# A change to a kernel

A Trainium2 kernel in raw Bass. Each change is traced through the code before it is run; then its result is given, and at the end why.

## The inputs

From the reference program:

~~~python
kernel_name = 'mk_gps_d1_gnn_r8_a2d5f0'
~~~

The reference program's inputs, by name, type and shape:

~~~text
x: float32 [1250, 512]
src: int32 [20000]
dst: int32 [20000]
L0_gnn_W1: float32 [512, 512]
L0_gnn_b1: float32 [512]
L0_gnn_W2: float32 [512, 512]
L0_gnn_b2: float32 [512]
L0_mix_Wq: float32 [512, 512]
L0_mix_Wk: float32 [512, 512]
L0_mix_Wv: float32 [512, 512]
L0_mix_W1: float32 [512, 512]
L0_mix_W2: float32 [512, 512]
L0_ffn_gate_weight: float32 [1, 512, 8]
L0_ffn_experts: float32 [8, 512, 512]
~~~

## The kernel

This version passes the check below. Parts that the changes do not touch are left out, as marked.

~~~python
from contextlib import ExitStack
import numpy as np
import concourse.bass as bass
from concourse import mybir
ALU = mybir.AluOpType
ACT = mybir.ActivationFunctionType
F32 = mybir.dt.float32
F32R = mybir.dt.float32r
BF16 = mybir.dt.bfloat16
F16 = mybir.dt.float16
I32 = mybir.dt.int32
I16 = mybir.dt.int16
# ... lines 13 to 16 left out
N, D, E = 1250, 512, 20000
NE, TOPK = 8, 1250 // 8
TT = 125
NT = N // TT
C = D // 128
ET = 125
NE_T = E // ET
W = 17
VISITS = [20, 10, 8, 7] + [6] * 3 + [5] * 5 + [4] * 17 + [3] * 45
NB = len(VISITS)
NV = sum(VISITS)
# ... lines 28 to 37 stand in the diff
ON_DVE = (0, 1, 2, 3, 5, 8)
LN_EPS, CLIP_EPS, SINKHORN = 1e-5, 1e-6, 8
SLOT = 128
REST = 32
QUADS = NT - 1
# ... lines 43 to 56 left out
TP = NE_T // 2
# ... lines 58 to 60 left out
KB = 1024
def psum_plan():
    uses, filled, readers, turn = {}, [0] * 8, [[] for _ in range(8)], {}
    def use(name, banks, *read_by):
        k = turn.get(banks, 0)
        turn[banks] = k + 1
        b = banks[k % len(banks)]
        uses[name] = (b, filled[b] + 1, readers[b])
        filled[b] += 1
        readers[b] = list(read_by)
    low, high = (0, 1, 2, 3), (4, 5, 6, 7)
# ... lines 72 to 85 stand in the diff
            use("kmb", (7,), ("k_shift", NT))
    for c in range(C):
        use(f"tt{c}", low, ("th_ready", c + 1), ("tl_ready", c + 1))
    use("ranks", (5,), ("tiles_step", 3))
# ... lines 90 to 101 stand in the diff
    for i in range(NT + 1):
# ... lines 103 to 145 left out
def block_columns():
    edges = [min(W * b, N) for b in range(NB + 1)]
# ... lines 148 to 157 left out
    return edges, column
# ... lines 159 to 173 stand in the diff
        if count:
            found.append((unit, n, range(v, v + count)))
# ... lines 176 to 187 left out
def gps_block(nc, x_in, src_t, dst_t, rows_in, gW1T, gb1, gW2T, gb2, WqT, WkT, Wv, mW1, mW2T,
              gate_w, experts, out):
    plan = psum_plan()
    scratch = nc.dram_tensor("scratch", [N + 1, 2 * D], F32).ap()
    with ExitStack() as ctx:
# ... lines 193 to 199 stand in the diff
            off = areas[area][0]
            areas[area][0] += size + (-size) % 32
            assert areas[area][0] <= areas[area][1], (name, areas[area])
            return at(name, shape, dt, off / KB)
        def sem(name):
            return ctx.enter_context(nc.semaphore(name))
# ... lines 206 to 211 left out
        XNH, XNL = pair("XN", [128, NT, D], 60, 20)
# ... lines 213 to 215 left out
        TH, TL = pair("T", [128, C, D], 109)
# ... lines 217 to 219 left out
        W1H, W1L = pair("W1", [128, C, D], 125)
        VPH, VPL = pair("VP", [128, C, D], 125)
        AL = at("AL", [128, NT, N], I8, 125)
        W2H, W2L = pair("W2", [128, C, D], 141)
        WVH, WVL = pair("WV", [128, C, D], 141)
        WQH, WQL = pair("WQ", [128, C, D], 173)
        G1H, G1L = pair("G1", [128, C, D], 173)
        MPH, MPL = pair("MP", [128, C, D], 157)
        G2H, G2L = pair("G2", [128, C, D], 157)
        WKH, WKL = pair("WK", [128, C, D], 173)
# ... lines 230 to 236 stand in the diff
        ZH = at("ZH", [128, C, N], F32R, 137.25)
# ... lines 238 to 240 left out
        YT = at("YT", [128, 2, C, TT + 3], F32, 157.5)
# ... lines 242 to 257 left out
        first = small("first", [128, NV], F32, "p")
        left = small("left", [128, 2, NB], F32, "p")
        ESUM = small("ESUM", [128, D], F32, "p")
        ident = small("ident", [128, 128], F32, "a")
        onesr = small("onesr", [128, 128], F32R, "a")
        ones = onesr[:].bitcast(F32)
# ... lines 264 to 278 left out
        over = small("over", [128, 1], F32, "a")
# ... lines 280 to 287 left out
        rsum = small("rsum", [128, 2, NT], F32, "a")
# ... lines 289 to 300 stand in the diff
        s10 = small("s10", [128, 2, NT], F32, "c")
# ... lines 302 to 318 left out
        before = small("before", [128, NE, NT + 1], BF16, "c")
# ... lines 320 to 335 left out
        gate = small("gate", [128, 3, NT], BF16, "c")
# ... lines 337 to 345 left out
        PSUM = ctx.enter_context(nc.psum_tensor("ps", [128, 8 * 512], F32))
        PS = [PSUM[:, 512 * b:512 * (b + 1)] for b in range(8)]
        def view(name, chunks=C):
# ... lines 349 to 357 stand in the diff
            "k_stored kmax_step diag_ready rmax_ready q_exp q_ready k_shift k_exp eh_ready el_ready "
            "esum_step krs_ready e_used vph_ready vpl_ready th_ready tl_ready cph_ready "
# ... lines 360 to 366 stand in the diff
        scattered = [sem(f"scattered{s}") for s in range(4)]
        again = [sem(f"again{s}") for s in range(AGAIN)]
        again_used = [sem(f"again_used{s}") for s in range(AGAIN)]
# ... lines 370 to 377 stand in the diff
        def lo_of(name, c):
            if (name, c) in by_dve:
                return done["w_lo_dve"], by_dve.index((name, c)) + 1
            return done["w_lo_pool"], by_pool.index((name, c)) + 1
# ... lines 382 to 385 left out
        def reads(eng, name):
            eng.wait_ge(full[plan[name][0]], plan[name][1])
# ... lines 388 to 404 left out
        def _(sp):
            def rows(w):
                return w.rearrange("(c p) f -> p c f", p=128)
            def tiles(a, i, n=1):
                return a[TT * i:TT * (i + n), :].rearrange("(i p) f -> p i f", p=TT)
            def load_x(part):
                lo, hi = PARTS[part]
# ... lines 412 to 432 stand in the diff
                    sp.wait_ge(*lo_of(last, c))
                load_weight(name, w)
                if name == "wq":
                    sp.wait_ge(done["esum_step"], NT)
# ... lines 437 to 439 left out
                        sp.dma_start(X[p], tiles(x_in, 0, NT)[p]).then_inc(loads["x_again"], 16)
# ... lines 441 to 452 left out
                    sp.dma_start(tiles(rows_kept, i)[p, :, D:2 * D], X[p, i:i + 1, :]).then_inc(done["st_scratch"], 16)
# ... lines 454 to 456 left out
                    sp.dma_start(tiles(rows_kept, i)[p, :, 0:D], Y[p, i:i + 1, :]).then_inc(done["st_scratch"], 16)
# ... lines 458 to 482 left out
        def _(pool):
            count = [0]
            def link(ins):
                count[0] += 1
                ins.then_inc(done["pool_chain"], 1)
                pool.wait_ge(done["pool_chain"], count[0])
# ... lines 489 to 499 left out
            def split_lo(name, c):
                raw, hi, lo = splits[name]
                pool.wait_ge(*hi_of(name, c))
                nc.gpsimd.tensor_tensor(lo[:, c, :], raw[:, c, :], hi[:, c, :].bitcast(F32),
                                        ALU.subtract).then_inc(done["w_lo_pool"], 1)
            def rest_of_x(i):
# ... lines 506 to 511 stand in the diff
            split_lo("wk", 1)
            split_lo("wk", 2)
# ... lines 514 to 526 stand in the diff
                o = COLUMN[1, s]
                ins = nc.gpsimd.iota(first[:, o:o + n], [[W * NT, n]], base=W * NT, channel_multiplier=0,
                                     allow_small_or_imprecise_dtypes=True)
                if s + 1 < VISITS[1]:
# ... lines 531 to 536 stand in the diff
            link(nc.gpsimd.tensor_tensor(fold[:], ident[:, 0:NE], ident[:, REST:REST + NE], ALU.add))
# ... lines 538 to 543 stand in the diff
# ... lines 544 to 586 left out
        def _(pe):
            def opens(name):
                for what, value in plan[name][2]:
                    pe.wait_ge(done[what], value)
                return PS[plan[name][0]]
            def closes(name, ins):
                ins.then_inc(full[plan[name][0]], 1)
            def visits(unit, n):
                for v in VISITS_AT.get((unit, n), ()):
                    b, s = ORDER[v]
                    g = b // SIDE
                    if s == 0 and b % SIDE == 0:
                        if g < 2:
                            opens(f"adj{4 + g}")
                        else:
                            pe.wait_ge(done["adj_hi"], g - 1)
                    o = NT * (EDGES[b] - EDGES[SIDE * g])
                    pe.wait_ge(done["marked"], v + 1)
                    pe.matmul(PS[4 + g % 2][0:TT, o:o + width(b)], hot_s(v)[:, 0:TT], hot_d(v, width(b)), start=(s == 0),
                              stop=(s == VISITS[b] - 1), skip_group_check=True).then_inc(done["visited"], 1)
# ... lines 607 to 617 left out
            def product(name, ps, stationary, moving, **kw):
                closes(name, terms(ps, stationary, moving, **kw))
            def block_of(t, f, w=128, off=0):
                return lambda c: t[:, c, f * w + off:(f + 1) * w + off]
            def tile_of(t, i):
                return lambda c: t[:, i, c, 0:TT]
            def rows_of(t):
                return lambda c: t[:, c, :]
# ... lines 626 to 628 left out
            def warm(n):
# ... lines 630 to 636 stand in the diff
                ps = view(f"xt{i}")
                for c in range(C):
                    mm = pe.transpose(ps[:, c, 0:TT], XF[0:TT, i, 128 * c:128 * (c + 1)], ident[0:TT, 0:TT])
# ... lines 640 to 655 stand in the diff
                    turn_x(i + 2)
            def peak_rows():
                pe.wait_ge(done["diag_ready"], 1)
# ... lines 659 to 672 stand in the diff
                    opens("kmt")
# ... lines 674 to 676 left out
            def tile_ranks():
                pe.wait_ge(done["tiles_step"], 1)
                ps = opens("ranks")[0:TP, 0:2 * NB].rearrange("p (h b) -> p h b", h=2)
                for h in range(2):
                    pe.matmul(ps, tri[0:TP, 0:TP], touch[0:TP, h:h + 1, :].broadcast_to([TP, 2, NB]), start=(h == 0), stop=False,
                              skip_group_check=True)
                closes("ranks", pe.matmul(ps[:, 1, :], ident[0:TP, 0:TP], touch[0:TP, 0, :], start=False, stop=True,
                                          skip_group_check=True))
            def chosen_tiles():
                pe.wait_ge(done["tiles_step"], 3)
# ... lines 687 to 691 left out
                for h in range(2):
# ... lines 693 to 730 stand in the diff
# ... lines 731 to 733 left out
            def mix(i):
# ... lines 735 to 738 left out
                if i == 0:
                    pe.wait_ge(done["cpl_ready"], C)
# ... lines 741 to 752 stand in the diff
# ... lines 753 to 830 left out
            def last_logits():
# ... lines 832 to 836 left out
                closes("last", mm)
# ... lines 838 to 852 stand in the diff
# ... lines 853 to 999 left out
        def _(act):
            def copy(o, i, **kw):
# ... lines 1002 to 1008 stand in the diff
            def ps_of(name):
                return PS[plan[name][0]]
# ... lines 1011 to 1026 left out
                                     scale=rstd[0:TT, 2, i:i + 1]).then_inc(done["xf_act"], 1)
# ... lines 1028 to 1043 stand in the diff
            store_k(1)
# ... lines 1045 to 1055 left out
            round_x(3)
# ... lines 1057 to 1077 stand in the diff
            round_x(6)
# ... lines 1079 to 1084 left out
            def round_exp(i):
                act.wait_ge(done["k_exp"], i + 1)
                if i >= 4:
# ... lines 1088 to 1101 stand in the diff
            act.wait_ge(done["esum_step"], NT)
            for c in range(C):
                reads(act, f"tt{c}")
                copy(TH[:, c, :], ps_of(f"tt{c}")[:]).then_inc(done["th_ready"], 1)
            stored = [0]
            def groups_ending(unit, first=0, last=24):
                for n in range(first, last):
                    for v in VISITS_AT.get((unit, n), ()):
                        b, s = ORDER[v]
                        if s == VISITS[b] - 1 and (b % SIDE == SIDE - 1 or b == NB - 1):
                            store_counts(b // SIDE, v)
            def store_counts(g, v):
# ... lines 1114 to 1116 left out
# ... lines 1117 to 1126 stand in the diff
                    reads(act, f"xq{i - 2}")
# ... lines 1128 to 1134 stand in the diff
                groups_ending(f"q{i}")
# ... lines 1136 to 1171 left out
            def copy_end(name, n):
                reads(act, name)
                if n == 0:
                    act.wait_ge(done["lq_ready"], NT - 2)
                h = slice(C // 2 * n, C // 2 * (n + 1))
                copy(YT[:, (NT - 1) % 2, h, 0:TT], view(name)[:, 0:C // 2, 0:TT]).then_inc(done["yt_ready"], 1)
# ... lines 1178 to 1184 stand in the diff
# ... lines 1185 to 1227 left out
        def _(dve):
            V = nc.vector
            count = [0]
            def link(ins):
                count[0] += 1
                ins.then_inc(done["dve_chain"], 1)
                dve.wait_ge(done["dve_chain"], count[0])
            def after(name, value):
                dve.wait_ge(done[name], value)
            def ps_of(name):
                return PS[plan[name][0]]
# ... lines 1239 to 1275 left out
            def split_lo(name, c):
                raw, hi, lo = splits[name]
                dve.wait_ge(*hi_of(name, c))
                V.tensor_tensor(lo[:, c, :], raw[:, c, :], hi[:, c, :].bitcast(F32), ALU.subtract).then_inc(done["w_lo_dve"], 1)
# ... lines 1280 to 1290 left out
            def edges_of_tiles():
# ... lines 1292 to 1313 stand in the diff
# ... lines 1314 to 1327 left out
            peak(5)
# ... lines 1329 to 1338 stand in the diff
                link(V.tensor_scalar(a, src, float(TT // 2), 1.0 / TT, ALU.subtract, ALU.mult))
# ... lines 1340 to 1348 left out
                V.scalar_tensor_tensor(keys[0:TP, 2], a, 1.0, keys[0:TP, 1], ALU.add, ALU.subtract).then_inc(done["tiles_step"], 1)
# ... lines 1350 to 1354 left out
                dve.sem_inc(done["tiles_step"], 1)
            def choose_tiles():
# ... lines 1357 to 1369 left out
                dve.sem_inc(done["tiles_step"], 1)
            def tiles_left():
                link(V.tensor_tensor(left[0:TP], left[0:TP], touch[0:TP], ALU.mult))
                V.tensor_reduce(over[0:TP, 0:1], left[0:TP].rearrange("p h b -> p (h b)"), AX, ALU.add).then_inc(done["tiles_step"], 1)
# ... lines 1374 to 1382 stand in the diff
                after("k_stored", i + 1)
                V.tensor_tensor(K[0:TT, i, :], K[0:TT, i, :], ps_of("kmb")[0:TT, :], ALU.subtract).then_inc(done["k_shift"], 1)
# ... lines 1385 to 1387 left out
            def add_exp(i):
# ... lines 1389 to 1391 left out
                else:
                    after("esum_step", i)
                    ins = V.tensor_tensor(ESUM[0:TT, :], ESUM[0:TT, :], K[0:TT, i, :], ALU.add)
                ins.then_inc(done["esum_step"], 1)
            reads(dve, "kmt")
            link(V.tensor_reduce(kmt[:], view("kmt")[:, :, 0:TT], AX, ALU.max))
# ... lines 1398 to 1414 stand in the diff
                if i + 2 < NT:
# ... lines 1416 to 1418 left out
# ... lines 1419 to 1426 stand in the diff
            add_exp(NT - 1)
# ... lines 1428 to 1436 stand in the diff
                V.tensor_scalar(krs[:, 1, :], krs[:, 0, :], float(D) ** -0.5, None, ALU.mult).then_inc(done["krs_ready"], 1)
            def context_left(c):
                after("cph_ready", c + 1)
                V.scalar_tensor_tensor(CPL[:, c, :], ps_of(f"cp{c}")[:], krs[:, 1, c:c + 1], CPH[:, c, :].bitcast(F32),
                                       ALU.mult, ALU.subtract).then_inc(done["cpl_ready"], 1)
            marked = [0]
            def mark_next(n=1):
                for _, _, vs in CHUNKS_OF_VISITS[marked[0]:marked[0] + n]:
                    for v in vs:
                        b, s = ORDER[v]
                        c = COLUMN[b, s]
                        if v == 0:
                            after("home_ready", 1)
                            after("place_key", 1)
                        if v == IN_A:
                            reads(dve, f"cp{C - 1}")
                        if slot_free(v):
                            after("visited", slot_free(v))
                        V.tensor_scalar(hot_d(v, width(b)), places[0:ET, 0:width(b)], PLACES[0:ET, c:c + 1], None, ALU.is_equal)
                        V.tensor_scalar(hot_s(v), iota[0:ET, :], HOME[0:ET, c:c + 1], None, ALU.is_equal).then_inc(done["marked"], 1)
                marked[0] += n
# ... lines 1458 to 1467 left out
            def add_mix(i):
                reads(dve, f"xq{i}")
                if i == 0:
                    dve.wait_ge(loads["x_again"], 16 * len(CUTS))
# ... lines 1472 to 1494 stand in the diff
# ... lines 1495 to 1520 left out
            def h2_left(i):
                after("h2h_ready", i + 1)
                V.tensor_tensor(H2L[0:TT, i, :], ps_of(f"h2_{i}")[0:TT, :], H2H[0:TT, i, :].bitcast(F32), ALU.subtract).then_inc(done["h2l_ready"], 1)
            dve.wait_ge(loads["b1"], 16)
            for i in range(NT):
                add_bias(1, i)
# ... lines 1527 to 1533 stand in the diff
# ... lines 1534 to 1589 left out
            def expert_left(e, n):
                after("exp_hi", e + 1)
                half = slice(C // 2 * n, C // 2 * (n + 1))
                ins = V.tensor_tensor(WEL[e][:, half, :], RAW_E[e][:, half, :], WEH[e][:, half, :].bitcast(F32),
# ... lines 1594 to 1596 left out
            def first_left():
                dve.wait_ge(done["st_out"], 16 * len(CUTS) * NT)
                dve.wait_ge(done["st_scratch"], 16 * KEPT)
                for o, part in zip(LEFT_0, (slice(0, 2), slice(2, 3), slice(3, 4))):
                    ins = V.tensor_tensor(o[:], RAW_E[0][:, part, :], WEH[0][:, part, :].bitcast(F32), ALU.subtract)
# ... lines 1602 to 1617 left out
            for i in range(NT - 1):
# ... lines 1619 to 1628 left out
                if i in (5, 6):
# ... lines 1630 to 1635 stand in the diff
            for h in (slice(0, D // 2), slice(D // 2, D)):
# ... lines 1637 to 1642 left out
# ... lines 1643 to 1649 stand in the diff
            link(V.tensor_scalar(r, v, 1.5, g, ALU.add, ALU.mult))
            reads(dve, "last")
            link(V.scalar_tensor_tensor(last8[t, 0, :], gate_sum[t], away[t, i:i + 1], ps_of("last")[t, 0:NE], ALU.mult, ALU.add))
            V.tensor_scalar(P8[t, i, :], last8[t, 0, :], r, CLIP_EPS, ALU.mult, ALU.max)
            reads(dve, "logits")
            link(V.tensor_scalar(P8[t, 0:i, :], ps_of("logits")[t, 0:i * NE].rearrange("p (i e) -> p i e", e=NE), CLIP_EPS, None, ALU.max))
# ... lines 1656 to 1733 left out
            V.tensor_scalar(idx_half[u], ps[:, column(0)], 1.0, 2.0, ALU.max, ALU.mult).then_inc(done["from_ready"], 1)
            V.tensor_scalar(idx[u, 0, :], ps, 1.0, None, ALU.max).then_inc(done["from_ready"], 1)
            link(V.tensor_scalar(tokv[u, 2, :], ps, 0.0, 8192.0, ALU.is_equal, ALU.mult))
            V.scalar_tensor_tensor(idx[u, 1, :], ps, -1.0, tokv[u, 2, :], ALU.add, ALU.add).then_inc(done["idx_ready"], 1)
# ... lines 1738 to 1818 left out
~~~

## The check

Each version is built for the chip and then run in the instruction-level simulator with its race detector on. The run must end, and the outputs must be finite and agree with the reference within bounds. A version can fail by a data race, a semaphore race, a deadlock, NaN or inf, wrong values, a read of memory that it has not written, or a refusal by the build. The simulator fills memory that was never written with NaN and refuses most reads of bytes that still belong to an earlier tile. The race detector takes semaphore waits and drains, with what follows from them, as order. Queue order serves between TensorE's matmuls and transposes, except in the row-tile case below; on another engine it does not order a compute instruction's write after an earlier compute instruction's read, whatever the distance. It also counts as data races, when nothing orders them, two engines on one PSUM bank and 32-partition quadrant, reads included; two matmuls from different row tiles of one tiling mode into one bank and quadrant; and two Pool instructions in which different Q7 cores both read or both write the same 16 partitions, the cores being counted from each operand's start partition. A wait on an engine's compute instruction covers its earlier compute instructions. Most reads of SBUF or PSUM bytes last written under another tensor's name are refused, padding included.

## Change 1, to the kernel above

~~~diff
--- before.py
+++ after.py
@@ -28,10 +28,11 @@
 SIDE = 3
 NG = -(-NB // SIDE)
 HOTW = SIDE * W * NT
+MIX_BANKS, VALUE_BANKS = (6, 2, 7, 3), (6, 7, 0, 1)
 RING_A, RING_B = 6, 16
 AGAIN = 2
 WHOLE = 1.5 * 2.0 ** 23
-WARM, WARMER = 12, 8
+WARM = 9
 CHUNKS = [(0, 416), (416, 832), (832, N)]
 PARTS = [(0, 1), (1, 2), (2, 3), (3, 5), (5, 8), (8, NT)]
 ON_ACT = (4, 6, 7, 9)
@@ -72,14 +73,15 @@
     def turned(i):
         if i < NT:
             use(f"xt{i}", high, ("xth_ready", i + 1), ("xtl_ready", i + 1))
+    for c, b in enumerate(MIX_BANKS):
+        use(f"mp{c}", (b,), ("mph_ready", c + 1), ("mpl_ready", c + 1))
     turned(0)
     turned(1)
-    use("gsums", (3,), ("gsum_ready", 1))
     for i in range(NT):
         use(f"k{i}", low, ("k_stored", i + 1), ("kmax_step", i + 1))
         turned(i + 2)
     for c in range(C):
-        use(f"mp{c}", (4, 5, 6), ("mph_ready", c + 1), ("mpl_ready", c + 1))
+        use(f"vp{c}", (4, 5, 6), ("vph_ready", c + 1), ("vpl_ready", c + 1))
         if c == 0:
             use("kmt", (7,), ("diag_ready", 1))
         if c == 1:
@@ -90,12 +92,9 @@
     use("homes", (6,), ("home_ready", 1))
     use("keys", (5,), ("place_key", 1))
     use("flag", (7,), ("flag_ready", 1))
-    for c in range(C):
-        use(f"vp{c}", (6, 7), ("vph_ready", c + 1), ("vpl_ready", c + 1))
-        if c == 0:
-            use("ks", (5,), ("krs_ready", 1))
-    for c in range(C):
-        use(f"cp{c}", low, ("cph_ready", c + 1), ("cpl_ready", c + 1))
+    use("ks", (5,), ("krs_ready", 1))
+    for c, b in enumerate(VALUE_BANKS):
+        use(f"cp{c}", (b,), ("cph_ready", c + 1), ("cpl_ready", c + 1))
     for b in (4, 5):
         uses[f"adj{b}"] = (b, None, readers[b])
         readers[b] = [("adj_hi", NG)]
@@ -159,15 +158,14 @@
 EDGES, COLUMN = block_columns()
 ORDER = [(b, s) for b in range(NB) for s in range(VISITS[b])]
 def visits_in_products():
-    spots = [("vp0", 6, 3)]
-    for u in ("vp1", "vp2", "vp3", "cp0", "cp1", "cp2", "cp3"):
-        spots += [(u, n, 3) for n in (0, 6)]
+    spots = [("cp", n, 3) for n in range(0, 48, 6)]
     for i in range(NT + 1):
         if i < NT:
             spots += [(f"q{i}", 0, 4), (f"q{i}", 6, 4 if i % 4 == 1 else 3)]
         if i:
             spots += [(f"x{i - 1}", n, 3 if n == 12 else 4) for n in (0, 6, 12, 18)]
-    spots += [(f"h{i}", 6, 3) for i in range(NT)]
+    for i in range(NT - 1):
+        spots += [(f"h{i}", 0, 2), (f"h{i}", 6, 3)]
     found, v = [], 0
     for unit, n, count in spots:
         count = min(count, NV - v)
@@ -193,7 +191,7 @@
         base = nc.sbuf_base + (-nc.sbuf_base) % 32
         def at(name, shape, dt, off):
             return nc.alloc_sbuf_tensor_at(name, shape, dt, offset=base + int(off * KB))
-        areas = {"a": [197 * KB, int(207.8 * KB)], "p": [125 * KB, 135 * KB], "k": [120 * KB, 125 * KB],
+        areas = {"a": [197 * KB, int(207.8 * KB)], "p": [100 * KB, 106 * KB], "k": [120 * KB, 125 * KB],
                  "c": [int(161.5 * KB), 173 * KB], "m": [int(189.5 * KB), 197 * KB]}
         def small(name, shape, dt, area):
             size = int(np.prod(shape[1:])) * mybir.dt.size(dt)
@@ -230,7 +228,7 @@
         EH, EL = pair("E", [128, 4, D], 173)
         CPH, CPL = pair("CP", [128, C, D], 141)
         diag = at("diag", [128, C, 128], F32R, 173)
-        RAW_K = at("RAW_K", [128, C, D], F32, 157)
+        RAW_K = at("RAW_K", [128, C, D], F32, 92)
         RAW_2 = at("RAW_2", [128, C, D], F32, 165)
         RAW_A = at("RAW_A", [128, C, D], F32, 189)
         RAW_G2 = at("RAW_G2", [128, C, D], F32, 109)
@@ -289,12 +287,11 @@
         kmt = small("kmt", [128, C], F32, "a")
         krs = small("krs", [128, 2, C], F32, "a")
         flag = small("flag", [128, 1], I32, "a")
-        gw1 = small("gw1", [128, C, NE], F32, "a")
         gate_sum = small("gate_sum", [128, NE], F32, "a")
         gw = small("gw", [128, C, NE], F32, "c")
         gw32 = small("gw32", [128, C, REST], F32, "c")
         fold = small("fold", [128, NE], F32, "c")
-        LQ = small("LQ", [128, 2, TT], F32, "c")
+        LQ = small("LQ", [128, 2, TT + 1], F32, "c")
         P8 = small("P8", [128, NT, NE], F32, "c")
         last8 = small("last8", [128, 2, NE], F32, "c")
         s8 = small("s8", [128, 2, NE], F32, "c")
@@ -349,9 +346,10 @@
             return PS[plan[name][0]].rearrange("p (c t) -> p c t", c=chunks)
         full = [sem(f"bank_full{b}") for b in range(8)]
         ld_x = [sem(f"ld_x{p}") for p in range(len(PARTS))]
-        ld_wk = [sem(f"ld_wk{c}") for c in range(C)]
-        loads = {n: sem(f"ld_{n}") for n in ("edges", "w1", "w2", "wq", "wv", "b1", "b2", "g1",
-                                             "g2", "gate", "gate1", "pairs", "x_again", *(f"again{g}" for g in range(1, 4)), *(f"exp{e}" for e in range(NE)))}
+        ld_wk = [sem(f"ld_wk{c}") for c in range(C // 2)]
+        ld_pair = [sem(f"ld_pair{c}") for c in range(C)]
+        loads = {n: sem(f"ld_{n}") for n in ("edges", "first_w1", "wq", "wv", "b1", "b2", "g1",
+                                             "g2", "gate", "pairs", "x_again", *(f"again{g}" for g in range(1, 4)), *(f"exp{e}" for e in range(NE)))}
         done = {n: sem(n) for n in (
             "consts rconsts ranges begun w_hi w_lo_dve w_lo_pool exp_hi el_split dve_chain pool_chain var_ready sqrt_ready inv_ready xf_act xf_dve xnh_ready "
             "xnl_ready xth_ready xtl_ready tiles_step home_ready place_key mph_ready mpl_ready "
@@ -360,7 +358,7 @@
             "cpl_ready again_chain marked visited adj_hi q_inv qth_ready qtl_ready mix_added "
             "flag_ready again_full again_go zh_ready zl_ready ac_ready ac_used h1_biased h1h_ready h1l_ready h2_biased h2h_ready h2l_ready "
             "x_final var2_ready sqrt2_ready inv2_ready y_ready yt_ready logit_steps lq_ready p_ready limit_ready sign_count ind_ready "
-            "gsum_ready from_ready rank_in tie_ready order_in place_ready route_ready idx_ready gate_in gate_ready st_scratch "
+            "from_ready rank_in tie_ready order_in place_ready route_ready idx_ready gate_in gate_ready st_scratch "
             "st_out ftr_ready ftr_half fth_ready ftl_ready rest_ready rest_half fo_ready").split()}
         gathered = [sem(f"gathered{r}") for r in range(RING)]
         kept_half = sem("kept_half")
@@ -370,8 +368,8 @@
         splits = {"wk": (RAW_K, WKH, WKL), "w2": (RAW_2, W2H, W2L), "w1": (RAW_A, W1H, W1L),
                   "wv": (RAW_A, WVH, WVL), "wq": (RAW_A, WQH, WQL), "g1": (RAW_A, G1H, G1L),
                   "g2": (RAW_G2, G2H, G2L)}
-        chunks = [(n, c) for n in splits for c in range(C)]
-        by_dve = [("wk", 0), ("wk", 3), ("w1", 1), ("w1", 3)] + [(n, c) for n in ("wv", "wq", "g1") for c in range(C)]
+        chunks = [(n, c) for c in range(C) for n in ("w1", "w2")] + [(n, c) for n in ("wk", "wv", "wq", "g1", "g2") for c in range(C)]
+        by_dve = [("w1", c) for c in range(C)] + [("wk", 0), ("wk", 3), ("wv", 1), ("wv", 3)] + [("g1", c) for c in range(C)]
         by_pool = [x for x in chunks if x not in by_dve]
         def hi_of(name, c):
             return done["w_hi"], chunks.index((name, c)) + 1
@@ -412,21 +410,25 @@
                 for p in CUTS:
                     sp.dma_start(X[p, lo:hi, :], tiles(x_in, lo, hi - lo)[p]).then_inc(ld_x[part], 16)
             def load_wk(c):
-                sp.dma_start(RAW_K[:, c, :], WkT[128 * c:128 * (c + 1), :]).then_inc(ld_wk[c], 16)
+                sp.dma_start(RAW_K[:, c, :], WkT[128 * c:128 * (c + 1), :]).then_inc(ld_wk[c // 2], 16)
+            def load_pair(c):
+                f = slice(128 * c, 128 * (c + 1))
+                sp.dma_start(RAW_A[:, c, :], mW1[f, :]).then_inc(ld_pair[c] if c else loads["first_w1"], 16)
+                sp.dma_start(RAW_2[:, c, :], mW2T[f, :]).then_inc(ld_pair[c], 16)
             def load_weight(name, w):
                 sp.dma_start(splits[name][0][:], rows(w)).then_inc(loads[name], 16)
+            for c in range(C - 1):
+                load_pair(c)
             load_x(0)
+            load_pair(C - 1)
             load_wk(0)
             load_wk(1)
             load_x(1)
-            sp.dma_start(gw1[:], rows(gate_w[0])).then_inc(loads["gate1"], 16)
             load_wk(2)
             load_wk(3)
             for part in range(2, len(PARTS)):
                 load_x(part)
             sp.dma_start(ROWS[0:TP], rows_in).then_inc(loads["edges"], 16)
-            load_weight("w2", mW2T)
-            load_weight("w1", mW1)
             for last, name, w in (("w1", "wv", Wv), ("wv", "wq", WqT), ("wq", "g1", gW1T)):
                 sp.wait_ge(*hi_of(last, C - 1))
                 for c in range(C):
@@ -506,6 +508,8 @@
                 pool.wait_ge(done["xnh_ready"], i + 1)
                 nc.gpsimd.tensor_tensor(XNL[0:TT, i, :], XF[0:TT, i, :], XNH[0:TT, i, :].bitcast(F32),
                                         ALU.subtract).then_inc(done["xnl_ready"], 1)
+            for c in range(C):
+                split_lo("w2", c)
             for v in sorted(set(VISITS)):
                 b = VISITS.index(v)
                 link(nc.gpsimd.memset(turns[:, b:b + VISITS.count(v)], float(v)))
@@ -514,13 +518,12 @@
             pool.wait_ge(*xf_of(5))
             for i in range(4):
                 rest_of_x(i)
-            for c in range(C):
-                split_lo("w2", c)
-            split_lo("w1", 0)
-            split_lo("w1", 2)
+            split_lo("wv", 0)
+            split_lo("wv", 2)
             for i in range(4, NT):
                 rest_of_x(i)
-            reads(pool, f"mp{C - 1}")
+            reads(pool, f"k{NT - 1}")
+            pool.wait_ge(done["xnl_ready"], NT)
             link(nc.gpsimd.memset(first[:, 0:VISITS[0]], 0.0))
             for s in range(VISITS[1]):
                 n = sum(s < x for x in VISITS[1:])
@@ -531,6 +534,8 @@
                     link(ins)
             ins.then_inc(done["ranges"], 1)
             for c in range(C):
+                split_lo("wq", c)
+            for c in range(C):
                 split_lo("g2", c)
             reads(pool, f"h2_{NT - 1}")
             link(nc.gpsimd.memset(gw32[:], 0.0))
@@ -538,6 +543,7 @@
             for q in range(2, C):
                 link(nc.gpsimd.tensor_tensor(fold[:], fold[:], ident[:, REST * q:REST * q + NE], ALU.add))
             pool.wait_ge(loads["gate"], 16)
+            link(nc.gpsimd.memset(YT[:, 0, :, TT:TT + 1], 1.0))
             nc.gpsimd.tensor_copy(gw32[:, :, 0:NE], gw[:]).then_inc(done["rconsts"], 1)
             link(nc.gpsimd.tensor_copy(ones16[:], ones[:]))
             link(nc.gpsimd.tensor_copy(tri16[:], tri[:]))
@@ -630,7 +636,6 @@
                 for _ in range(n):
                     pe.matmul(PS[plan["k0"][0]][:, 0:500], HOT_D[:, 0:128], HOT_D[:, 500:1000], start=True, stop=True)
             warm(WARM)
-            pe.wait_ge(done["consts"], 1)
             def turn_x(i):
                 pe.wait_ge(*xf_of(i))
                 opens(f"xt{i}")
@@ -640,16 +645,31 @@
                 closes(f"xt{i}", mm)
             def wk_ready(c):
                 pe.wait_ge(*lo_of("wk", c))
+            def mix_weights(c, f, a, b, first=False, last=False):
+                w = ((W1H, W1L)[a], (W2H, W2L)[b])
+                return pe.matmul(PS[plan[f"mp{f}"][0]][:], w[0][:, c, 128 * f:128 * (f + 1)], w[1][:, c, :], start=first, stop=last)
+            for c in range(C - 1):
+                pe.wait_ge(*hi_of("w2", c))
+                for f in range(C):
+                    mix_weights(c, f, 0, 0, first=(c == 0))
+                pe.wait_ge(*lo_of("w1", c))
+                for f in range(C):
+                    mix_weights(c, f, 1, 0)
+                pe.wait_ge(*lo_of("w2", c))
+                for f in range(C):
+                    mix_weights(c, f, 0, 1)
+            pe.wait_ge(done["consts"], 1)
             turn_x(0)
-            pe.wait_ge(loads["gate1"], 16)
-            ps = opens("gsums")
-            for c in range(C):
-                mm = pe.matmul(ps[0:TT, 0:NE], ones[:, 0:TT], gw1[:, c, :], start=(c == 0), stop=(c == C - 1))
-            closes("gsums", mm)
-            warm(WARMER - 4)
+            pe.wait_ge(*lo_of("w1", C - 1))
+            pe.wait_ge(*lo_of("w2", C - 1))
+            for f in range(C):
+                mix_weights(C - 1, f, 0, 0)
+                pe.matmul(PS[plan[f"mp{f}"][0]][:, 128 * f:128 * (f + 1)], ident[:], ident[:], start=False, stop=False)
+                mix_weights(C - 1, f, 1, 0)
+                closes(f"mp{f}", mix_weights(C - 1, f, 0, 1, last=True))
             for i in range(NT):
                 pe.wait_ge(done["xtl_ready"], i + 1)
-                inside = {0: (1, 4), 1: (2, 4), 2: (3, 5), 4: (5, 3)}.get(i)
+                inside = {0: (1, 4), 1: (2, 6), 2: (3, 5), 4: (5, 3)}.get(i)
                 kw = dict(between=lambda: turn_x(inside[0]), at=inside[1]) if inside else {}
                 tile_product(f"k{i}", i, WKH, WKL, before=wk_ready if i == 0 else None, **kw)
                 if i >= 2 and i != 3 and i + 2 < NT:
@@ -659,14 +679,10 @@
                 closes("kmb", pe.matmul(opens("kmb")[0:TT, :], onesr[:, 0:TT], diag[:].rearrange("p c f -> p (c f)"),
                                         start=True, stop=True))
             for c in range(C):
-                pe.wait_ge(*lo_of("w2", c))
-                pe.wait_ge(*lo_of("w1", c))
+                pe.wait_ge(*lo_of("wv", c))
+            pe.wait_ge(done["mpl_ready"], C)
             for c in range(C):
-                ps = opens(f"mp{c}")
-                def add_one(k):
-                    if k == 1:
-                        pe.matmul(ps[:, 128 * c:128 * (c + 1)], ident[:], ident[:], start=False, stop=False)
-                product(f"mp{c}", ps[:], (block_of(W1H, c), block_of(W1L, c)), (rows_of(W2H), rows_of(W2L)), before=add_one,
+                product(f"vp{c}", opens(f"vp{c}")[:], (block_of(WVH, c), block_of(WVL, c)), (rows_of(MPH), rows_of(MPL)),
                         between=peak_rows if c == 1 else None, at=8)
                 if c == 0:
                     pe.wait_ge(done["kmax_step"], NT)
@@ -693,38 +709,35 @@
                     for n in (1, 2):
                         mm = pe.matmul(ps, keys[0:TP, n, h, :], SEL[0:TP, h, :], start=(h == 0 and n == 1), stop=(h == 1 and n == 2))
                 closes("keys", mm)
-            def context(i):
+            def context(i, c):
                 pe.wait_ge(done["xnl_ready"], i + 1)
                 pe.wait_ge(done["el_ready"], i + 1)
+                ps = opens(f"tt{c}") if i == 0 else PS[plan[f"tt{c}"][0]]
+                f = slice(128 * c, 128 * (c + 1))
+                for n, (x, e) in enumerate(((XNH, EH), (XNH, EL), (XNL, EH))):
+                    mm = pe.matmul(ps[:], x[0:TT, i, f], e[0:TT, i % 4, :], start=(i == 0 and n == 0),
+                                   stop=(i == NT - 1 and n == 2))
+                if i == NT - 1:
+                    closes(f"tt{c}", mm)
+                elif c == C - 1:
+                    mm.then_inc(done["e_used"], 1)
+            for i in range(NT - 2):
                 for c in range(C):
-                    ps = opens(f"tt{c}") if i == 0 else PS[plan[f"tt{c}"][0]]
-                    f = slice(128 * c, 128 * (c + 1))
-                    for n, (x, e) in enumerate(((XNH, EH), (XNH, EL), (XNL, EH))):
-                        mm = pe.matmul(ps[:], x[0:TT, i, f], e[0:TT, i % 4, :], start=(i == 0 and n == 0),
-                                       stop=(i == NT - 1 and n == 2))
-                    if i == NT - 1:
-                        closes(f"tt{c}", mm)
-                    elif c == C - 1:
-                        mm.then_inc(done["e_used"], 1)
-            for i in range(NT):
-                context(i)
+                    context(i, c)
                 if i == 1:
                     tile_ranks()
                 if i == 6:
                     chosen_tiles()
-                if i == NT - 2:
-                    pe.wait_ge(done["tiles_step"], 4)
-                    closes("flag", pe.matmul(opens("flag")[0:1, 0:1], over[0:TP, 0:1], ones[0:TP, 0:1], start=True, stop=True))
-            pe.wait_ge(*lo_of("wv", C - 1))
+            pe.wait_ge(done["tiles_step"], 4)
+            closes("flag", pe.matmul(opens("flag")[0:1, 0:1], over[0:TP, 0:1], ones[0:TP, 0:1], start=True, stop=True))
             for c in range(C):
-                product(f"vp{c}", opens(f"vp{c}")[:], (block_of(WVH, c), block_of(WVL, c)), (rows_of(MPH), rows_of(MPL)),
-                        unit=f"vp{c}")
-                if c == 0:
-                    pe.wait_ge(done["esum_step"], NT)
-                    ps = opens("ks")
-                    for f in range(C):
-                        mm = pe.matmul(ps[:, f:f + 1], ESUM[0:TT, 128 * f:128 * (f + 1)], ones[0:TT, 0:1], start=True, stop=True)
-                    closes("ks", mm)
+                for i in (NT - 2, NT - 1):
+                    context(i, c)
+            pe.wait_ge(done["esum_step"], NT)
+            ps = opens("ks")
+            for f in range(C):
+                mm = pe.matmul(ps[:, f:f + 1], ESUM[0:TT, 128 * f:128 * (f + 1)], ones[0:TT, 0:1], start=True, stop=True)
+            closes("ks", mm)
             def turn_q(i):
                 pe.wait_ge(done["q_ready"], i + 1)
                 opens(f"qt{i}")
@@ -741,12 +754,19 @@
                     pe.wait_ge(done["cph_ready"], C)
                 product(f"xq{i}", ps, (tile_of(QTH, i % 2), tile_of(QTL, i % 2)), (rows_of(CPH), rows_of(CPL)), first=False,
                         unit=f"x{i}", base=12)
-            def vp_ready(c):
-                pe.wait_ge(done["vpl_ready"], c + 1)
-            pe.wait_ge(done["tl_ready"], C)
+            pe.wait_ge(done["vpl_ready"], C)
+            n = 0
             for c in range(C):
-                product(f"cp{c}", opens(f"cp{c}")[:], (block_of(TH, c), block_of(TL, c)), (rows_of(VPH), rows_of(VPL)),
-                        before=vp_ready if c == 0 else None, unit=f"cp{c}")
+                pe.wait_ge(done["tl_ready"], c + 1)
+                for f in range(C):
+                    ps = opens(f"cp{f}") if c == 0 else PS[plan[f"cp{f}"][0]]
+                    for k, (t, v) in enumerate(((TH, VPH), (TH, VPL), (TL, VPH))):
+                        visits("cp", n)
+                        n += 1
+                        mm = pe.matmul(ps[:], t[:, c, 128 * f:128 * (f + 1)], v[:, c, :], start=(c == 0 and k == 0),
+                                       stop=(c == C - 1 and k == 2))
+                    if c == C - 1:
+                        closes(f"cp{f}", mm)
             pe.wait_ge(*lo_of("wq", C - 1))
             for i in range(NT):
                 tile_product(f"q{i}", i, WQH, WQL, unit=f"q{i}")
@@ -838,15 +858,19 @@
             def quads(i):
                 pe.wait_ge(done["yt_ready"], i + 1)
                 ps = opens(f"lq{i}")
+                w = TT + (i == 0)
                 for c in range(C):
-                    mm = pe.matmul(ps[REST * c:REST * (c + 1), 0:TT], gw32[:, c, :], YT[:, i % 2, c, 0:TT], start=True, stop=True,
+                    mm = pe.matmul(ps[REST * c:REST * (c + 1), 0:w], gw32[:, c, :], YT[:, i % 2, c, 0:w], start=True, stop=True,
                                    skip_group_check=True)
                     if c < C - 1:
                         mm.then_inc(done["logit_steps"], 1)
                 closes(f"lq{i}", mm)
             def folded(i):
                 pe.wait_ge(done["lq_ready"], i + 1)
-                mm = pe.matmul(PS[plan["logits"][0]][0:TT, NE * i:NE * (i + 1)], LQ[:, i % 2, :], fold[:],
+                if i == 0:
+                    pe.matmul(PS[plan["logits"][0]][0:TT, NE * QUADS:NE * (QUADS + 1)], LQ[:, 0, TT:TT + 1].broadcast_to([128, TT]), fold[:],
+                              start=True, stop=True)
+                mm = pe.matmul(PS[plan["logits"][0]][0:TT, NE * i:NE * (i + 1)], LQ[:, i % 2, 0:TT], fold[:],
                                start=True, stop=True)
                 if i + 1 < QUADS:
                     mm.then_inc(done["logit_steps"], 1)
@@ -1002,7 +1026,11 @@
                 return nc.scalar.activation(o, i, ACT.Copy, **kw)
             def split_hi(name, c):
                 if name == "wk":
-                    act.wait_ge(ld_wk[c], 16)
+                    act.wait_ge(ld_wk[c // 2], 32)
+                elif (name, c) == ("w1", 0):
+                    act.wait_ge(loads["first_w1"], 16)
+                elif name in ("w1", "w2"):
+                    act.wait_ge(ld_pair[c], 32 if c else 16)
                 else:
                     act.wait_ge(loads[name], 16)
                 copy(splits[name][1][:, c, :], splits[name][0][:, c, :]).then_inc(done["w_hi"], 1)
@@ -1028,16 +1056,28 @@
             def store_k(i):
                 reads(act, f"k{i}")
                 copy(K[0:TT, i, :], ps_of(f"k{i}")[0:TT, :]).then_inc(done["k_stored"], 1)
+            def store_mix(c):
+                reads(act, f"mp{c}")
+                copy(MPH[:, c, :], ps_of(f"mp{c}")[:]).then_inc(done["mph_ready"], 1)
+            for c in range(C - 1):
+                split_hi("w1", c)
+                split_hi("w2", c)
             root(0)
+            split_hi("w1", C - 1)
+            split_hi("w2", C - 1)
             split_hi("wk", 0)
             split_hi("wk", 1)
             turned_x(0)
             root(1)
             split_hi("wk", 2)
             split_hi("wk", 3)
+            store_mix(0)
             turned_x(1)
+            store_mix(1)
             root(2)
+            store_mix(2)
             store_k(0)
+            store_mix(3)
             round_x(0)
             turned_x(2)
             root(3)
@@ -1057,21 +1097,17 @@
             store_k(4)
             turned_x(6)
             root(5)
-            split_hi("w2", 0)
-            split_hi("w2", 1)
+            split_hi("wv", 0)
+            split_hi("wv", 1)
             store_k(5)
             turned_x(7)
             normalise_on_act(9)
-            split_hi("w2", 2)
-            split_hi("w2", 3)
+            split_hi("wv", 2)
+            split_hi("wv", 3)
             store_k(6)
             turned_x(8)
-            split_hi("w1", 0)
-            split_hi("w1", 1)
             store_k(7)
             turned_x(9)
-            split_hi("w1", 2)
-            split_hi("w1", 3)
             round_x(4)
             store_k(8)
             round_x(5)
@@ -1088,14 +1124,12 @@
                     act.wait_ge(done["e_used"], i - 3)
                 copy(EH[0:TT, i % 4, :], K[0:TT, i, :]).then_inc(done["eh_ready"], 1)
             for c in range(C):
-                reads(act, f"mp{c}")
-                copy(MPH[:, c, :], ps_of(f"mp{c}")[:]).then_inc(done["mph_ready"], 1)
+                reads(act, f"vp{c}")
+                copy(VPH[:, c, :], ps_of(f"vp{c}")[:]).then_inc(done["vph_ready"], 1)
                 exp_k(c)
                 round_exp(c)
             for i in range(C, NT):
                 exp_k(i)
-                if i < 2 * C:
-                    split_hi("wv", i - C)
                 round_exp(i)
             reads(act, "homes")
             copy(HOME[0:ET, :], ps_of("homes")[0:ET, 0:NV]).then_inc(done["home_ready"], 1)
@@ -1117,10 +1151,8 @@
                 act.wait_ge(done["visited"], v + 1)
                 nc.scalar.activation(AT[0:TT, :, lo:hi], counts_of(g), ACT.Copy).then_inc(done["adj_hi"], 1)
             for c in range(C):
-                groups_ending(f"vp{c}")
-                reads(act, f"vp{c}")
-                copy(VPH[:, c, :], ps_of(f"vp{c}")[:]).then_inc(done["vph_ready"], 1)
                 split_hi("wq", c)
+            groups_ending("cp", 0, 48)
             def round_q(i):
                 reads(act, f"qt{i}")
                 if i >= 2:
@@ -1128,7 +1160,6 @@
                 copy(QTH[:, i % 2, :, 0:TT], view(f"qt{i}")[:, :, 0:TT]).then_inc(done["qth_ready"], 1)
             act.wait_ge(done["krs_ready"], 1)
             for c in range(C):
-                groups_ending(f"cp{c}")
                 reads(act, f"cp{c}")
                 copy(CPH[:, c, :], ps_of(f"cp{c}")[:], scale=krs[:, 1, c:c + 1]).then_inc(done["cph_ready"], 1)
             for i in range(NT):
@@ -1178,7 +1209,8 @@
             def copy_lq(i):
                 reads(act, f"lq{i}")
                 act.wait_ge(done["logit_steps"], (C - 1) * (i + 1) + max(i - 1, 0))
-                copy(LQ[:, i % 2, :], ps_of(f"lq{i}")[:, 0:TT]).then_inc(done["lq_ready"], 1)
+                w = TT + (i == 0)
+                copy(LQ[:, i % 2, 0:w], ps_of(f"lq{i}")[:, 0:w]).then_inc(done["lq_ready"], 1)
             def split_expert(e):
                 act.wait_ge(loads[f"exp{e}"], 16)
                 copy(WEH[e][:], RAW_E[e][:]).then_inc(done["exp_hi"], 1)
@@ -1292,22 +1324,30 @@
                 dve.wait_ge(loads["edges"], 16)
                 V.tensor_reduce(grp[0:TP, 0, :], ROWS[0:TP, 1], AX, ALU.min)
                 link(V.tensor_reduce(grp[0:TP, 1, :], ROWS[0:TP, 1], AX, ALU.max))
+            def mix_left(c):
+                after("mph_ready", c + 1)
+                V.tensor_tensor(MPL[:, c, :], ps_of(f"mp{c}")[:], MPH[:, c, :].bitcast(F32), ALU.subtract).then_inc(done["mpl_ready"], 1)
+            for c in range(C - 1):
+                split_lo("w1", c)
             moments(0, statistics(0))
             normalise(0)
+            split_lo("w1", C - 1)
             split_lo("wk", 0)
             moments(1, statistics(1))
             x_left(0)
             normalise(1)
             split_lo("wk", 3)
-            reads(dve, "gsums")
-            V.tensor_copy(gate_sum[t], ps_of("gsums")[t, 0:NE]).then_inc(done["gsum_ready"], 1)
             moments(2, statistics(2))
             x_left(1)
+            mix_left(0)
             normalise(2)
+            mix_left(1)
             statistics(3)
             moments(3, statistics(4))
             x_left(2)
+            mix_left(2)
             normalise(3)
+            mix_left(3)
             statistics(5)
             peak(0)
             x_left(3)
@@ -1329,10 +1369,10 @@
             edges_of_tiles()
             x_left(8)
             peak(6)
-            split_lo("w1", 1)
+            split_lo("wv", 1)
             x_left(9)
             peak(7)
-            split_lo("w1", 3)
+            split_lo("wv", 3)
             peak(8)
             peak(9)
             def edge_keys(src, dst, a, part, home, place, link=link):
@@ -1374,9 +1414,9 @@
             def chosen_keys():
                 reads(dve, "keys")
                 V.tensor_tensor(PLACES[0:ET, :], ps_of("keys")[0:ET, 0:NV], first[0:ET, :], ALU.subtract).then_inc(done["place_key"], 1)
-            def mix_left(c):
-                after("mph_ready", c + 1)
-                V.tensor_tensor(MPL[:, c, :], ps_of(f"mp{c}")[:], MPH[:, c, :].bitcast(F32), ALU.subtract).then_inc(done["mpl_ready"], 1)
+            def value_left(c):
+                after("vph_ready", c + 1)
+                V.tensor_tensor(VPL[:, c, :], ps_of(f"vp{c}")[:], VPH[:, c, :].bitcast(F32), ALU.subtract).then_inc(done["vpl_ready"], 1)
             def shift(i):
                 if i == 0:
                     reads(dve, "kmb")
@@ -1398,17 +1438,17 @@
             for c in range(C):
                 ins = V.tensor_scalar(diag[:, c, :], ident[:], kmt[:, c:c + 1], None, ALU.mult)
             ins.then_inc(done["diag_ready"], 1)
-            mix_left(0)
+            value_left(0)
             touched_blocks()
             shift(0)
-            mix_left(1)
+            value_left(1)
             shift(1)
             exp_left(0)
-            mix_left(2)
+            value_left(2)
             shift(2)
             exp_left(1)
             row_keys()
-            mix_left(3)
+            value_left(3)
             shift(3)
             for i in range(2, NT):
                 exp_left(i)
@@ -1419,8 +1459,6 @@
                 if i == 5:
                     tiles_left()
                 add_exp(i - 2)
-                if C <= i < 2 * C:
-                    split_lo("wv", i - C)
                 if i == 8:
                     chosen_keys()
             add_exp(NT - 2)
@@ -1428,9 +1466,6 @@
             def total_left(c):
                 after("th_ready", c + 1)
                 V.tensor_tensor(TL[:, c, :], ps_of(f"tt{c}")[:], TH[:, c, :].bitcast(F32), ALU.subtract).then_inc(done["tl_ready"], 1)
-            def value_left(c):
-                after("vph_ready", c + 1)
-                V.tensor_tensor(VPL[:, c, :], ps_of(f"vp{c}")[:], VPH[:, c, :].bitcast(F32), ALU.subtract).then_inc(done["vpl_ready"], 1)
             def value_scale():
                 reads(dve, "ks")
                 link(V.reciprocal(krs[:, 0, :], ps_of("ks")[:, 0:C]))
@@ -1472,23 +1507,20 @@
                 V.tensor_tensor(X[0:TT, i, :], ps_of(f"xq{i}")[0:TT, :], X[0:TT, i, :], ALU.add).then_inc(done["mix_added"], 1)
             reads(dve, "flag")
             V.tensor_scalar(flag[0:1, 0:1], ps_of("flag")[0:1, 0:1], 0.5, None, ALU.is_gt).then_inc(done["flag_ready"], 1)
+            total_left(0)
             mark_next()
-            total_left(0)
             total_left(1)
             total_left(2)
             mark_next()
             total_left(3)
+            value_scale()
+            mark_next(6)
+            context_left(0)
+            context_left(1)
             mark_next()
-            for c in range(C):
-                value_left(c)
-                if c == 0:
-                    value_scale()
-                mark_next()
-                split_lo("wq", c)
-                mark_next()
-            for c in range(C):
-                context_left(c)
-                mark_next(2)
+            context_left(2)
+            context_left(3)
+            mark_next(3)
             for i in range(NT + 1):
                 if i < NT and i:
                     mark_next()
@@ -1527,7 +1559,7 @@
                 if i:
                     h1_left(i - 1)
                 if marked[0] < len(CHUNKS_OF_VISITS):
-                    mark_next()
+                    mark_next(2)
             h1_left(NT - 1)
             assert marked[0] == len(CHUNKS_OF_VISITS)
             dve.wait_ge(loads["pairs"], 32)
@@ -1630,6 +1662,8 @@
                     expert_left(1, i - 5)
                 if i == 7:
                     radix_tables()
+                    after("logit_steps", C)
+                    V.tensor_copy(gate_sum[t], ps_of("logits")[t, NE * QUADS:NE * (QUADS + 1)])
             i = NT - 1
             residual((3 + i) * NT, TT * i, TT * (i + 1))
             reads(dve, f"o{i}")
@@ -1643,7 +1677,7 @@
             V.tensor_scalar(away[t, i:i + 1], mv[t, i, 0:1], -1.0, None, ALU.mult)
             reads(dve, f"lq{i - 1}")
             after("logit_steps", (C - 1) * i + i - 2)
-            V.tensor_copy(LQ[:, (i - 1) % 2, :], ps_of(f"lq{i - 1}")[:, 0:TT]).then_inc(done["lq_ready"], 1)
+            V.tensor_copy(LQ[:, (i - 1) % 2, 0:TT], ps_of(f"lq{i - 1}")[:, 0:TT]).then_inc(done["lq_ready"], 1)
             link(V.tensor_scalar(v, mv[t, i, 1:2], LN_EPS, -0.5, ALU.add, ALU.mult))
             after("sqrt2_ready", NT)
             link(V.tensor_scalar(v, g, v, g, ALU.mult, ALU.mult))
~~~

### Trace

1. Hunks in order.
- Constants: `MIX_BANKS` (6,2,7,3), `VALUE_BANKS` (6,7,0,1), `WARM` 9, `WARMER` removed.
- Plan: `mp` first on its banks, `gsums` removed, `vp` on (4,5,6), `ks` bank 5, `cp` on `VALUE_BANKS`.
- Visit spots: eight `cp` spots; `h` spots for i < 9, two each.
- Area "p" to 100–106 KB; `RAW_K` to 92 KB; `gw1` removed; `LQ` one column wider.
- Semaphores: `ld_wk` halved, `ld_pair`, `first_w1`; `chunks` reordered and `by_dve` changed.
- SP: pair loads first.
- Pool: `w2` splits first, `wv` 0/2, `wq`; wait on `k9` and `xnl_ready`; memset of `YT[:, 0, :, 125]`.
- PE: `mp` product at the start, `vp` moved up, `context` split, `cp` interleaved, wider `quads`, extra `folded` matmul.
- ACT and DVE: reordered to match; `gate_sum` copied from `logits`.

2. Load semaphores. `ld_pair[0]` gets only `w2` chunk 0 (16), `first_w1` only `w1` chunk 0; c ≥ 1 gets 32 and ACT waits 32. `ld_wk[c // 2]` gets two loads, waited at 32. Every wait is a full count.

3. Split order. `chunks`: w1_0, w2_0 … w1_3, w2_3, wk, wv, wq, g1, g2. ACT issues w1/w2 0–2, then 3, wk 0–3, wv 0–3, wq 0–3: equal. DVE issues w1 0–3, wk0, wk3, wv1, wv3: equal to `by_dve`. `by_pool` is w2 0–3, wk1, wk2, wv0, wv2, wq, g2; Pool issues that order.

4. Visit count. NV = 45+18+25+68+135 = 291. Spots: cp 24; q 40 + 33 (i = 1, 5, 9 give 4) = 73; x 10×15 = 150; h 9×5 = 45; total 292, the last clipped to 2, so 18 h chunks, the last 16 of them consumed by `mark_next(2)`. DVE marks before the q loop: old 3+8+8 = 19 chunks against 15 spots; new 1+1+6+1+3 = 12 against 8. The lead of 4 is preserved.

5. Banks at the start. `mix_weights` has no `opens`; banks 6, 2, 7, 3 are first used here, `warm` sits on k0's bank 0. Later users: xt2 (6), xt3 (7), k2 (2), k3 (3) open on `mph`/`mpl` of mp0, mp2, mp1, mp3. Is there a cycle? turn_x(2) inside k1 needs `mix_left(0)`, which follows `x_left(1)` on DVE and needs `store_mix(0)`, after `turned_x(0)` on ACT. k2 needs `xtl_ready` 3 and `mix_left(1)`; turn_x(3) inside k2 needs `mix_left(2)` and `normalise(3)`, which need `root(3)` after `turned_x(2)` on ACT, needing only xt2. k3 needs `mix_left(3)`, after `normalise(3)`. No wait points backwards. The identity matmul reads `ident` after `consts`, moved above `turn_x(0)`. In the last chunk PE waits both lo counts, which follow the hi counts.

6. Space. `RAW_K` occupies 92–100 KB, inside XNL (80–100 KB, 2 KB per tile): tiles 6–9. Pool writes those after its own wk1/wk2 reads and after `xnh_ready` from ACT, whose `round_x(6)` follows the wk hi copies. DVE's wk3 read precedes `x_left(1)`, so k1, `store_k(1)` and `round_x(6)` follow it. Pool's own reads: wk2 lo → k0 → `store_k(0)` → `round_x`: covered by semaphores. Area p: first 1184, left 608, ESUM 2048 plus unprinted tensors; it aliases 100–106 KB, whose earlier tenant is left out; `reads(pool, "k9")` and `xnl_ready` NT guard the XT and XF candidates. `YT` ends at 157.5 KB + 4096 B = 161.5 KB, where "c" begins.

7. Does VP overwrite W1 (125 KB) early, or WV overwrite W2 (141 KB)? `split_hi("wv")` follows `store_mix(3)`, which waited for mp3's close, covering all mp matmuls. Lo writers wait on those hi counts. VPH copies follow likewise. MP at 157–173 overlays RAW_2 (165–173) with MPL: `mix_left(0)` follows mp0 close, which follows `lo_of("w2", 3)`; all RAW_2 reads are done. SP loads `wv` into RAW_A after all `w1` hi and lo counts.

8. WQ at 173–189 overlays E. ACT's `split_hi("wq", c)` now follows the TH copies, which wait on tt0–tt3 closes; tt3 closes last, after every E read. Pool's WQL writes wait on that hi. `e_used`: `round_exp(9)` needs 6, given by i = 5; PE increments for i 0–8. CP at 141 overlays WV, whose readers `vp` finished earlier.

9. `cp` banks: 6 after `homes`, 7 after `flag`, 0 and 1 after tt0, tt1 (`opens` waits th/tl). Low-rotation: ten k uses put tt0..tt3 on 2, 3, 0, 1, so cp2 (bank 0) waits tl_ready 3, cp3 (bank 1) waits tl_ready 4 at c = 0. DVE reaches `total_left(3)` after two chunks of marks, which need only `home_ready` and `place_key`. No cycle. Removing four `low` uses (cp; gsums used its own tuple) leaves rotation mod 4 unchanged.

10. adj4/adj5 readers: bank 4 last vp3 (`vpl_ready` 4), bank 5 `ks` (`krs_ready`). Group 1 starts at visit 38, beyond the 24 cp visits; group 0 ends at v = 37, so `groups_ending("cp")` is empty and ACT does not stall. `value_scale` precedes `mark_next(6)`. Does `mark_next(6)` stall on `IN_A`'s `reads(dve, "cp3")` or on free slots? Visits 6–23 are consumed inside the cp product; if IN_A ≥ 24, it passes. IN_A is left out.

11. `quads(0)` reads `YT[:, 0, c, 125]`. Pool's memset precedes the `gw32` copy that raises `rconsts`, which PE must already await for `gw32`; the wait line is left out. YT aliases G2H; Pool waited on h2_9's close. Do earlier tenants or full-width YT writers touch column 125? Printed copies write 0:TT. fp32 matmul of 126 columns is legal. `copy_lq(0)` writes 126 columns from all four quadrants written; `folded(0)` reads LQ column 125 with a step-0 stationary, a form whose legality the Trainium skill does not say; a step-0 moving operand already appears in `tile_ranks`. Output columns 72–79 fit the bank; later `start=True` clears bits only.

12. The `gate_sum` copy reads the `logits` bank after `logit_steps` ≥ 4. Order on PE: quads(0) gives 3; copy_lq's formula 3(i+1) + (i−1) implies folded(j) precedes the end of quads(j+2)'s wait, e.g. quads0 (3), quads1 (6), folded0 (7) or folded0 at 4. If quads1 comes first, count 4 does not cover the matmul directly; at i = 7, however, DVE has waited on `o7`, later on PE than folded(0) most likely. The bank concern remains: later `folded(i)` writes the same bank and quadrants 0–3. The DVE copy carries no increment; except for the last fold, folded(i) waits `lq_ready` i+1 from ACT, which follows `yt_ready` and `y_ready` from DVE. Some folds for tiles whose y came before the copy (around 5–7) are neither awaited by DVE (count 4 only) nor waiting on the copy. The check counts two engines on one bank and quadrant as a race; the Trainium skill, PSUM — Partial Sum Buffer, states that disjoint columns still collide. The PE interleaving of `folded` with `o{i}` is left out; if folds lag such that none falls between `o7` and DVE's next increment, it closes, but a fold per tile sits there in any steady loop.

13. Ranking. No deadlock, unwritten read or build refusal appears in steps 2–11. The unguarded DVE read of `logits` beside running `folded` matmuls is the leading fault; forecast a PSUM data race.

Verdict before the run: it fails with a data race (chance of passing: 36 in 100).

### Result

The version failed with a data race.

~~~text
PsumBankConflict: PSUM bank conflict (core 0): DVE READ(ps) and the earlier PE WRITE(ps) both use PSUM bank 7, partitions 0-31, and nothing orders them: the earlier instruction is PE instruction #1874 and engine DVE is only synchronized with PE instructions through #1836.
Prior Instruction I-3878 :  PE Matmult wait:S[lq_ready]>=6 out=[dt.float32@ps_set+3624:[[4096, 125], [1, 8]]] in=[dt.float32@fold_178_set:[[8, 128], [1, 8]], dt.float32@LQ_179_set+126:[[252, 128], [1, 125]]] start_tensor_calc=True stop_tensor_calc=True tile_size=(128, 128) tile_position=(0, 0)  update:S[logit_steps]++1
Current Instruction I-7893 : DVE TensorCopy wait:S[logit_steps]>=4 out=[dt.float32@gate_sum_175_set:[[8, 125], [1, 8]]] in=[dt.float32@ps_set+3656:[[4096, 125], [1, 8]]] 
~~~

## Trying a fix

Step 12 found this: PE #1874, waiting `lq_ready` >= 6, is folded(5), writing bank 7 columns 40-47; DVE, synchronized through #1836, copies column 72. The count `C` bounds no later fold. Reading `gate_sum` after the `logits` close, before `last8`, covers every fold.

~~~diff
--- before.py
+++ after.py
@@ -1663,6 +1663,4 @@
                 if i == 7:
                     radix_tables()
-                    after("logit_steps", C)
-                    V.tensor_copy(gate_sum[t], ps_of("logits")[t, NE * QUADS:NE * (QUADS + 1)])
             i = NT - 1
             residual((3 + i) * NT, TT * i, TT * (i + 1))
@@ -1683,4 +1681,6 @@
             link(V.tensor_scalar(v, g, v, g, ALU.mult, ALU.mult))
             link(V.tensor_scalar(r, v, 1.5, g, ALU.add, ALU.mult))
+            reads(dve, "logits")
+            link(V.tensor_copy(gate_sum[t], ps_of("logits")[t, NE * QUADS:NE * (QUADS + 1)]))
             reads(dve, "last")
             link(V.scalar_tensor_tensor(last8[t, 0, :], gate_sum[t], away[t, i:i + 1], ps_of("last")[t, 0:NE], ALU.mult, ALU.add))
~~~

The copy now follows every fold, and `link` orders it before `last8`. DVE has already raised `lq_ready` for the last fold, so the earlier wait should close no cycle; it moves past no increment that PE is likely to need. Later bank 7 writers already wait for the P8 reads behind it. What remains is an unprinted earlier use of `gate_sum`, or a value fault in the broadcast fold that the race hid. Chance of passing: 86 in 100.

The patched version passed the check.

The pass confirms that no race, deadlock or wrong value shows in the check's run; the patched version was not run on a chip. The patch cures the fault: DVE reads `logits` only after the bank's close. It gives up the early `gate_sum` copy among the folds and keeps the rest of the change. The copy reads columns 72 to 79 of the bank, not column 72 alone. That no left-out line needs `gate_sum` earlier was a guess, and that later writers of bank 7 wait for the `P8` reads rests on plan entries that are left out; the pass bears both out for the check. The printed code shows no other place to mend.

## Why change 1 failed

The deciding rule is in the check and in the Trainium skill, PSUM — Partial Sum Buffer, which agree: two engines on one bank and quadrant need ordering even at disjoint columns. In the earlier kernel `gate_sum` came from its own plan entry `gsums`, guarded by `reads(dve, "gsums")` and `gsum_ready`.

On a chip, an overlap in time raises `PSUM_COLLISION` and the reader can get wrong values, per that page; not run.

The trace in hindsight. The forecast was right. Step 12 decided it, and the message settles its open doubt about the left-out PE interleaving: the unordered fold is one of those for tiles whose y came before the copy.

Step 9 has one false phrase, "0 and 1 after tt0, tt1": by its own rotation `tt2` and `tt3` hold banks 0 and 1. Its next sentence, which makes cp2 and cp3 wait for `tl_ready` 3 and 4, is right, so its conclusion stands.

Steps 6, 10 and 11 rested on left-out lines (area p tenants, `IN_A`, the `rconsts` wait). The patched version keeps those parts, the broadcast fold of step 11 included, and its pass settles them for the check only.

To carry over. When a change adds a read of spare columns in a PSUM bank that TensorE keeps writing in a loop, check that the read is ordered against every matmul into that bank and quadrant, before and after it, not only against the matmul that produced those columns.
